# A change to a kernel

A Trainium2 kernel in raw Bass. Each change is traced through the code before it is run; then its result is given, and at the end why.

## The inputs

From the reference program:

~~~python
kernel_name = 'mk_adaln_d1_jaxref_r8_5775f3'
_drawn_inputs = setup_inputs
def setup_inputs(seed: int=0):
    np.random.seed(seed)
    _w = jnp.asarray
    def _L0_attn_setup():
        import jax, jax.numpy as jnp
        import numpy as np
        DT = 1.0
        N_HEAD = 16
        key = jax.random.key(seed)
        ks = jax.random.split(key, 10)
        B, T, D = (2, 256, 128)
        s = 1.0 / np.sqrt(D)
        return {'x': jax.random.normal(ks[0], (B, T, D), dtype=jnp.float32), 'Wq': jax.random.uniform(ks[1], (D, D), jnp.float32, -s, s), 'bq': jnp.zeros((D,), jnp.float32), 'Wk': jax.random.uniform(ks[2], (D, D), jnp.float32, -s, s), 'bk': jnp.zeros((D,), jnp.float32), 'Wv': jax.random.uniform(ks[3], (D, D), jnp.float32, -s, s), 'bv': jnp.zeros((D,), jnp.float32), 'Wo': jax.random.uniform(ks[4], (D, D), jnp.float32, -s, s), 'bo': jnp.zeros((D,), jnp.float32), 'alpha': jnp.float32(0.01)}
    _L0_attn_in = _L0_attn_setup()
    def _L0_ffn_setup():
        import jax, jax.numpy as jnp
        import numpy as np
        B, S, D = (2, 256, 128)
        E, K, F = (16, 2, 64)
        FS = 128
        key = jax.random.key(seed)
        ks = jax.random.split(key, 8)
        def w(k, shape, fan_in):
            return jax.random.normal(k, shape, jnp.float32) / np.sqrt(fan_in).astype(np.float32)
        return {'x': jax.random.normal(ks[0], (B, S, D), jnp.float32), 'Wr': w(ks[1], (D, E), D), 'Wg': w(ks[2], (E, D, F), D), 'Wu': w(ks[3], (E, D, F), D), 'Wd': w(ks[4], (E, F, D), F), 'Sg': w(ks[5], (D, FS), D), 'Su': w(ks[6], (D, FS), D), 'Sd': w(ks[7], (FS, D), FS)}
    _L0_ffn_in = _L0_ffn_setup()
    _L0_c = _w((lambda *s: np.random.randn(*s).astype(np.float32) * 0.05)(8, 128))
    _L0_wmod = _w((lambda *s: np.random.randn(*s).astype(np.float32) * 0.05)(128, 6 * 128) * 128 ** (-0.5))
    _d = {'L0_attn_x': _L0_attn_in['x'], 'L0_attn_Wq': _L0_attn_in['Wq'], 'L0_attn_bq': _L0_attn_in['bq'], 'L0_attn_Wk': _L0_attn_in['Wk'], 'L0_attn_bk': _L0_attn_in['bk'], 'L0_attn_Wv': _L0_attn_in['Wv'], 'L0_attn_bv': _L0_attn_in['bv'], 'L0_attn_Wo': _L0_attn_in['Wo'], 'L0_attn_bo': _L0_attn_in['bo'], 'L0_attn_alpha': _L0_attn_in['alpha'], 'L0_ffn_Wr': _L0_ffn_in['Wr'], 'L0_ffn_Wg': _L0_ffn_in['Wg'], 'L0_ffn_Wu': _L0_ffn_in['Wu'], 'L0_ffn_Wd': _L0_ffn_in['Wd'], 'L0_ffn_Sg': _L0_ffn_in['Sg'], 'L0_ffn_Su': _L0_ffn_in['Su'], 'L0_ffn_Sd': _L0_ffn_in['Sd'], 'L0_c': _L0_c, 'L0_wmod': _L0_wmod}
    _x0 = _d['L0_attn_x']
    _d['L0_attn_x'] = jax.random.normal(jax.random.fold_in(jax.random.key(seed), 1), (8, 256, 128), dtype=_x0.dtype)
    del _x0
    return _d
def setup_inputs(seed=0):
    import zlib
    import numpy as np
    out = dict(_drawn_inputs(seed))
    spreads = {'L0_attn_bq': (0.0, 0.8),
     'L0_attn_bk': (0.0, 0.8),
     'L0_attn_bv': (0.0, 0.564),
     'L0_attn_bo': (0.0, 0.313)}
    factors = {'L0_attn_Wq': 8.0,
     'L0_attn_Wk': 8.0,
     'L0_attn_Wv': 8.0,
     'L0_attn_Wo': 3.802,
     'L0_ffn_Wr': 3.323,
     'L0_ffn_Wg': 3.324,
     'L0_ffn_Wu': 3.144,
     'L0_ffn_Wd': 3.139}
    for name, (base, spread) in spreads.items():
        noise = np.random.default_rng([zlib.crc32(name.encode()), seed]).standard_normal(out[name].shape)
        drawn = base * np.exp(spread * noise) if base else spread * noise
        out[name] = jnp.asarray(drawn.astype(out[name].dtype))
    for name, factor in factors.items():
        out[name] = (out[name] * factor).astype(out[name].dtype)
    return out
~~~

## The kernel

This version passes the check below. Parts that the changes do not touch are left out, as marked.

~~~python
from contextlib import ExitStack
import numpy as np
import concourse.bass as bass
from concourse import mybir
F32 = mybir.dt.float32
F32R = mybir.dt.float32r
BF16 = mybir.dt.bfloat16
ALU = mybir.AluOpType
ACT = mybir.ActivationFunctionType
AX_X = mybir.AxisListType.X
P = 128
NB, SEQ, D = 8, 256, 128
HEADS, HD = 16, 8
E, FE, FS = 16, 64, 128
EPS = 1e-5
CHUNK = 512
NCHUNK = NB * SEQ // CHUNK
TT = CHUNK // P
BPC = CHUNK // SEQ
QUAD = 4
NG = HEADS // QUAD
STEPS = BPC * HEADS
QUADS = STEPS // QUAD
SLOTS = 4
# ... lines 25 to 31 left out
FR = 3
# ... lines 33 to 39 left out
W_Q, W_K, W_V, W_O = range(4)
B_Q, B_K, B_V, B_O = range(4)
SA, CA1, SB_, CB1, GA, GB = range(6)
GA_IN, SB_IN, CB_IN, GB_IN = range(2, 6)
def build(nc, x, c_t, w_first, v_first, w_attn, vecs, alpha, w_r, w_gu, w_d, w_mod, lag, ident, out):
    x_v = x.rearrange("(n p) d -> p n d", p=P)
    out_v = out.rearrange("(n p) d -> p n d", p=P)
    cw_dram = nc.dram_tensor("cw_dram", [NCHUNK, E, CHUNK], F32)
    with ExitStack() as ctx:
# ... lines 49 to 52 left out
        id_f = sb("id_f", [P, P])
        decay = sb("decay", [P, BPC, SEQ])
        alpha_sb, nalpha = sb("alpha_sb", [P, 1]), sb("nalpha", [P, 1])
        wa_sb = sb("wa_sb", [P, 4, D])
        vec_sb = sb("vec_sb", [P, 4])
        wf_sb, vf_sb = sb("wf_sb", [P, 2, P]), sb("vf_sb", [P, 2, 3])
# ... lines 59 to 67 left out
        mod_t = sb("mod_t", [P, 6, NB])
        gate_s, gate_m = sb("gate_s", [P, 2, NB]), sb("gate_m", [P, 2, NB])
        bo2, ga_bo = sb("bo2", [P, 1]), sb("ga_bo", [P, NB])
        nhalf, spare = sb("nhalf", [P, TT]), sb("spare", [P, TT])
        x_all = sb("x_all", [P, NCHUNK * TT, D])
        stats, mv, var_e, rstd = (sb("stats", [P, TT, 6]), sb("mv", [P, TT, 2]),
# ... lines 74 to 76 left out
        xn, xn2 = sb("xn", [P, TT, D]), sb("xn2", [P, TT, D])
        nmean, nmr = sb("nmean", [P, TT]), sb("nmr", [P, TT])
        nmean2, nmr2 = sb("nmean2", [P, TT]), sb("nmr2", [P, TT])
        h_t, h2_t = sb("h_t", [P, CHUNK]), sb("h2_t", [P, CHUNK])
# ... lines 81 to 83 left out
        qk_st = sb("qk_st", [P, 2, NG, CHUNK], F32R)
        v_one = sb("v_one", [P, 2, TT * HEADS * VW + 16])
        sc = sb("sc", [P, RING, BPC, SEQ])
        mx = sb("mx", [P, RING, BPC])
        pr = sb("pr", [P, RING, BPC, SEQ])
        o_t = sb("o_t", [P, 2, CHUNK])
        rsum = sb("rsum", [P, TT * QUAD, 2])
        attn = sb("attn", [P, TT * QUAD, NG, HD])
        attn_t, res_t = sb("attn_t", [P, CHUNK]), sb("res_t", [P, CHUNK])
# ... lines 93 to 95 left out
        ex, rz, zs = sb("ex", [P, TT, E]), sb("rz", [P, TT]), sb("zs", [P, TT])
        cw = sb("cw", [P, TT, E])
        cw_t = sb("cw_t", [E, CHUNK])
        cwb = sb("cwb", [P, ROUTED, CHUNK])
        gate_u = sb("gate_u", [P, 2, CHUNK])
        act = sb("act", [P, FR, CHUNK])
        act_hi = sb("act_hi", [P, FR, CHUNK], F32R)
        act_lo = sb("act_lo", [P, FR, CHUNK], F32R)
# ... lines 104 to 113 stand in the diff
            "h2t_ok h2hi_ok h2lo_ok r_done lg_ok top_ok fill_ok ls_ok struck_ok ex_ok zs_ok rz_ok em_ok "
            "cw_ok cwt_done cwt_ok cw_out "
            "gate_done up_done silu_done mul_done act_ok ahi_ok alo_ok down_done yt_ok yx_done "
            "y_added").split()}
        s_st = [sem(f"stacked{g}") for g in range(NG)]
        s_cwb = [sem(f"cwb_in{u}") for u in range(ROUTED)]
        s_out = sem("out_written")
        block = ctx.enter_context(nc.Block())
        def of_chunk(ap, c):
            return ap[:, c, :]
        def xs_of(c):
            return x_all[:, c * TT:c * TT + TT, :]
        def stack_slot(eng, g, slot):
            bq, bk = SLOT_BLOCKS[slot]
            eng.dma_start(qk_st[slot:P:SLOTS, :, g, :].bitcast(F32),
                          qk[32 * g:32 * g + 32, bq:bk + 1:bk - bq, :].bitcast(F32)).then_inc(s_st[g], 16)
        def seq_cols(b):
# ... lines 131 to 155 stand in the diff
                sp.dma_start(cw_dram[c], cw_t[:]).then_inc(s["cw_out"], 16)
            def weights_in(c, u):
                if c:
                    sp.wait_ge(s["mul_done"], (c - 1) * ROUTED + u + 1)
                for k in range(2):
                    e = 2 * u + k
                    sp.dma_start(cwb[k * FE:k * FE + FE, u, :],
                                 cw_dram[c, e:e + 1, :].to_broadcast([FE, CHUNK])).then_inc(s_cwb[u], 16)
# ... lines 164 to 168 left out
            sp.wait_ge(s["cw_out"], 16)
# ... lines 170 to 172 left out
            for c in range(NCHUNK):
                for u in range(ROUTED):
                    if c + 1 < NCHUNK:
                        if u == 0:
                            sp.wait_ge(s["cw_out"], 16 * (c + 2))
                        weights_in(c + 1, u)
                    if u == 5 and c:
                        sp.wait_ge(s["y_added"], c)
                        sp.dma_start(out_v[:, (c - 1) * TT:c * TT, :], xs_of(c - 1)).then_inc(s_out, 16)
# ... lines 182 to 184 left out
            sp.wait_ge(s["y_added"], c + 1)
            sp.dma_start(out_v[:, c * TT:c * TT + TT, :], xs_of(c)).then_inc(s_out, 16)
            sp.wait_ge(s_out, 16 * NCHUNK)
        @block.gpsimd
        def _(pool):
            nc.gpsimd.memset(nhalf[:], -0.5).then_inc(s["pool_init"], 1)
            nc.gpsimd.memset(lg[:], NEG).then_inc(s["lg_init"], 1)
            def rstd_of(c, mv_, var_, rstd_, nmean_, ready, mid, done, neg, shifted):
                pool.wait_ge(s[ready], c + 1)
                nc.gpsimd.tensor_scalar(var_[:], mv_[:, :, 1], 1.0, EPS, ALU.mult, ALU.add).then_inc(s[mid], 1)
                if c:
                    pool.wait_ge(s[shifted], c)
                nc.gpsimd.tensor_scalar(nmean_[:], mv_[:, :, 0], -1.0, None, ALU.mult).then_inc(s[neg], 1)
                pool.wait_ge(s[mid], c + 1)
                nc.gpsimd.tensor_tensor(rstd_[:], var_[:], nhalf[:], ALU.pow).then_inc(s[done], 1)
            def shift_of(c, nmean_, rstd_, nmr_, ready, mid, done):
                pool.wait_ge(s[ready], c + 1)
                pool.wait_ge(s[mid], c + 1)
                nc.gpsimd.tensor_tensor(nmr_[:], nmean_[:], rstd_[:], ALU.mult).then_inc(s[done], 1)
# ... lines 204 to 213 left out
            def negdiff(i, q):
                for n in range(QUAD * q, QUAD * q + QUAD):
# ... lines 216 to 227 left out
            pool.wait_ge(s["pool_init"], 1)
            nc.gpsimd.memset(v_one[:], 0.0).then_inc(s["pool_init"], 1)
            pool.wait_ge(s["pool_init"], 2)
            for k in range(2):
                cells = v_one[:, k, 0:TT * HEADS * VW].rearrange("p (a w) -> p a w", w=VW)
                nc.gpsimd.memset(cells[:, :, VD + HD:VD + HD + 1], 1.0).then_inc(s["vone_ok"], 1)
# ... lines 234 to 236 left out
            for i in range(NCHUNK):
                for u in range(NU):
                    pool.wait_ge(s["ahi_ok"], i * NU + u + 1)
                    nc.gpsimd.tensor_tensor(act_lo[:, u % FR, :], act[:, u % FR, :],
                                            act_hi[:, u % FR, :].bitcast(F32), ALU.subtract).then_inc(s["alo_ok"], 1)
# ... lines 242 to 246 left out
        def _(act_e):
            def affine(dst, src, at, scale, bias):
                return nc.scalar.activation(dst, src, ACT.Identity, bias=bias[:, at:at + 1],
                                            scale=scale[:, at:at + 1])
            def h1(c):
                act_e.wait_ge(s["lnt_done"], c + 1)
                for b in range(BPC):
                    last = affine(h_t[:, seq_cols(b)], ps_m[:, seq_cols(b)], c * BPC + b,
                                  mod_t[:, CA1, :], mod_t[:, SA, :])
                last.then_inc(s["h_ok"], 1)
            def xn_of(c, rstd_, nmr_, dst, ready, done, tiles=range(TT)):
                act_e.wait_ge(s[ready], c + 1)
                for t in tiles:
                    last = nc.scalar.activation(dst[:, t, :], x_all[:, c * TT + t, :], ACT.Identity,
                                                bias=nmr_[:, t:t + 1], scale=rstd_[:, t:t + 1])
                if tiles[-1] == TT - 1:
                    last.then_inc(s[done], 1)
            def qk_hi_of(c, i, ps):
                act_e.wait_ge(s["qk_mm"], c * 2 + i + 1)
                if c and i == 0:
                    act_e.wait_ge(s_st[NG - 1], c * STACK)
                nc.scalar.activation(qk[:, (Q_HI, K_HI)[i], :], ps[:], ACT.Identity,
                                     bias=vec_sb[:, (B_Q, B_K)[i]:(B_Q, B_K)[i] + 1],
                                     scale=1.0).then_inc(s["qk_hi_ok"], 1)
            def v_take(c, ps):
                act_e.wait_ge(s["v_mm"], c + 1)
                if c > 1:
                    act_e.wait_ge(s["pv_done"], (c - 1) * QUADS)
                cells = v_one[:, c % 2, 0:TT * HEADS * VW].rearrange("p (a w) -> p a w", w=VW)
                nc.scalar.activation(cells[:, :, VD:VD + HD], ps[:].rearrange("p (a d) -> p a d", d=HD),
                                     ACT.Copy).then_inc(s["v_ok"], 1)
            def out_t(c, k):
                act_e.wait_ge(s["pv_done"], c * QUADS + 4 * k + 4)
                if 2 * c + k >= 2:
                    act_e.wait_ge(s["c_done"], 2 * c + k - 1)
                nc.scalar.activation(o_t[:, k, :], ps_o[:], ACT.Copy).then_inc(s["ot_ok"], 1)
            def exps(i, q, half):
                for n in range(QUAD * q + PAIR * half, QUAD * q + PAIR * half + PAIR):
                    act_e.wait_ge(s["t_done"], i * STEPS + n + 1)
                    if n % QUAD == 0 and (i or n >= RING):
                        act_e.wait_ge(s["pv_done"], i * QUADS + n // QUAD - 1)
                    nc.scalar.activation(pr[:, n % RING, :, :].rearrange("p a b -> p (a b)"), ps_t[n % 2][:],
                                         ACT.Exp, scale=-1.0).then_inc(s["exp_done"], 1)
            def attn_take(c):
                act_e.wait_ge(s["at_done"], c + 1)
                nc.scalar.activation(attn_t[:], ps_m[:], ACT.Copy).then_inc(s["at_ok"], 1)
            def gated(c):
                act_e.wait_ge(s["wo_done"], c + 1)
# ... lines 295 to 297 left out
            def h2(c, parts=(0, 1)):
                act_e.wait_ge(s["ln2t_done"], c + 1)
                for k in parts:
                    dst, done = ((h2_t[:], "h2t_ok"), (of_chunk(h2_hi, c), "h2hi_ok"))[k]
# ... lines 302 to 304 left out
                    last.then_inc(s[done], 1)
            def router_exp(c):
                act_e.wait_ge(s["ls_ok"], c + 1)
                nc.scalar.activation(ex[:], ex[:], ACT.Exp).then_inc(s["ex_ok"], 1)
            def weights_take(c):
                act_e.wait_ge(s["cwt_done"], c + 1)
                if c:
                    act_e.wait_ge(s["cw_out"], 16 * c)
                nc.scalar.activation(cw_t[:], ps_m[0:E, :], ACT.Copy).then_inc(s["cwt_ok"], 1)
            def split(k):
                if k == 0:
                    act_e.wait_ge(s["ld_ffn"], 48)
                nc.scalar.activation(wgu_hi[:, k, :, :], wgu_sb[:, k, :, :], ACT.Copy)
                nc.scalar.activation(wd_hi[:, k, :], wd_sb[:, k, :], ACT.Copy).then_inc(s["whi_ok"], 1)
            def early(i, q):
# ... lines 320 to 322 left out
                if q == 5 and not last:
                    qk_hi_of(i + 1, 1, ps_m)
            def late(i, q):
# ... lines 326 to 330 left out
                if q == 2 and nxt:
                    h1(i + 1)
                if q == 3 and nxt:
                    qk_hi_of(i + 1, 0, ps_m)
# ... lines 335 to 342 left out
                if q == 6 and nxt:
                    v_take(i + 1, ps_m)
                if q == (7 if nxt else 5) and i > 1:
                    weights_take(i - 2)
            def chunk(i):
                prev, nxt = i > 0, i < NCHUNK - 1
                for q in range(QUADS):
# ... lines 350 to 361 left out
                    if q == 1 and nxt:
                        xn_of(i + 1, rstd, nmr, xn, "nmr_ok", "xn_ok")
                    if q == 3 and i > 1:
                        router_exp(i - 2)
                    if not prev:
                        for k in SPLITS[q]:
                            split(k)
            act_e.wait_ge(s["ld_mod"], 32)
# ... lines 370 to 388 stand in the diff
            exps(NCHUNK - 1, QUADS - 1, 0)
            exps(NCHUNK - 1, QUADS - 1, 1)
            router_exp(NCHUNK - 2)
            def upper(i, u):
                act_e.wait_ge(s["act_ok"], i * NU + u + 1)
                if i or u >= FR:
                    act_e.wait_ge(s["down_done"], i * NU + u + 1 - FR)
                nc.scalar.activation(act_hi[:, u % FR, :], act[:, u % FR, :], ACT.Copy).then_inc(s["ahi_ok"], 1)
            def y_gated(c):
                act_e.wait_ge(s["down_done"], c * NU + NU)
                for b in range(BPC):
                    at = c * BPC + b
                    last = nc.scalar.activation(y_t[:, seq_cols(b)], ps_y[c % 2][:, seq_cols(b)], ACT.Identity,
                                                scale=mod_t[:, GB, at:at + 1])
                last.then_inc(s["yt_ok"], 1)
            c = NCHUNK - 1
            for i in range(NCHUNK):
                for u in range(NU):
                    act_e.wait_ge(s["gate_done"], i * NU + u + 1)
# ... lines 408 to 411 left out
                    else:
                        if n > 1:
                            act_e.wait_ge(s["act_ok"], n - 1)
# ... lines 415 to 443 left out
        def _(dve):
            def ln_stats(c, st, sem_st):
                for t in range(TT):
                    last = nc.vector.bn_stats(st[:, t, :], x_all[:, c * TT + t, :])
                last.then_inc(s[sem_st], 1)
            def ln_mean(c, st, mv_, sem_st, sem_mv):
                dve.wait_ge(s[sem_st], c + 1)
                for t in range(TT):
                    last = nc.vector.bn_aggr(mv_[:, t, :], st[:, t, :])
                last.then_inc(s[sem_mv], 1)
            def ln_apply0():
                dve.wait_ge(s["rstd_ok"], 1)
# ... lines 456 to 461 stand in the diff
                bias = vec_sb[:, (B_Q, B_K)[i]:(B_Q, B_K)[i] + 1]
                nc.vector.scalar_tensor_tensor(qk[:, (Q_LO, K_LO)[i], :], ps[:], bias,
                                               qk[:, (Q_HI, K_HI)[i], :].bitcast(F32), ALU.add,
                                               ALU.subtract).then_inc(s["qk_lo_ok"], 1)
            def norm(c, k):
                heads = ps_m[:].rearrange("p (a w) -> p a w", w=VW)[:, :, 0:2 * VD].rearrange(
                    "p a (l w) -> p a l w", l=2)
                dve.wait_ge(s["c_done"], 2 * c + k + 1)
                nc.vector.reciprocal(rsum[:], heads[:, :, :, HD]).then_inc(s["rs_ok"], 1)
# ... lines 471 to 473 left out
                nc.vector.tensor_tensor(attn[:, :, 2 * k:2 * k + 2, :], heads[:, :, :, 0:HD],
                                        rsum[:].unsqueeze(3).to_broadcast([P, TT * QUAD, 2, HD]),
                                        ALU.mult).then_inc(s["norm_ok"], 1)
            def residual(c):
                dve.wait_ge(s["rx_done"], c + 1)
                nc.vector.tensor_tensor(xs_of(c), xs_of(c), ps_m[:].rearrange("p (t d) -> p t d", t=TT),
                                        ALU.add).then_inc(s["x2_ok"], 1)
                dve.wait_ge(s["x2_ok"], c + 1)
            def h2_lo_of(c):
                dve.wait_ge(s["h2hi_ok"], c + 1)
                nc.vector.tensor_tensor(of_chunk(h2_lo, c), h2_t[:], of_chunk(h2_hi, c).bitcast(F32),
                                        ALU.subtract).then_inc(s["h2lo_ok"], 1)
            def r_take(c):
                dve.wait_ge(s["r_done"], c + 1)
                nc.vector.tensor_copy(lg[:, :, 0:E],
                                      ps_m[:, 0:TT * E].rearrange("p (t e) -> p t e", t=TT)).then_inc(s["lg_ok"], 1)
# ... lines 490 to 494 left out
            def r_shift(c):
                dve.wait_ge(s["top_ok"], c + 1)
                nc.vector.tensor_tensor(ex[:], lg[:, :, 0:E], top8[:, :, 0:1].to_broadcast([P, TT, E]),
                                        ALU.subtract).then_inc(s["ls_ok"], 1)
# ... lines 499 to 506 left out
            def r_sum(c):
                dve.wait_ge(s["ex_ok"], c + 1)
                nc.vector.tensor_reduce(zs[:], ex[:], AX_X, ALU.add).then_inc(s["zs_ok"], 1)
# ... lines 510 to 512 left out
            def r_keep(c):
                dve.wait_ge(s["struck_ok"], c + 1)
                nc.vector.scalar_tensor_tensor(cw[:], struck[:, :, 0:E], HUGE, ex[:], ALU.is_ge,
                                               ALU.mult).then_inc(s["em_ok"], 1)
            def r_weight(c):
                dve.wait_ge(s["em_ok"], c + 1)
                dve.wait_ge(s["rz_ok"], c + 1)
                nc.vector.tensor_tensor(cw[:], cw[:], rz[:].unsqueeze(2).to_broadcast([P, TT, E]),
                                        ALU.mult).then_inc(s["cw_ok"], 1)
            def head(i, n):
                dve.wait_ge(s["s_done"], i * STEPS + n + 1)
                if i or n >= RING:
                    dve.wait_ge(s["t_done"], i * STEPS + n - RING + 1)
                for t in range(BPC):
                    last = nc.vector.tensor_tensor_reduce(
                        sc[:, n % RING, t, :], ps_s[n % SB][:, t * SEQ:t * SEQ + SEQ], decay[:, t, :],
                        1.0, NEG, ALU.mult, ALU.max, mx[:, n % RING, t:t + 1])
                last.then_inc(s["ttr_done"], 1)
# ... lines 531 to 542 left out
            def split(k):
                dve.wait_ge(s["whi_ok"], k + 1)
                nc.vector.tensor_tensor(wgu_lo[:, k, :, :], wgu_sb[:, k, :, :],
                                        wgu_hi[:, k, :, :].bitcast(F32), ALU.subtract)
                nc.vector.tensor_tensor(wd_lo[:, k, :], wd_sb[:, k, :], wd_hi[:, k, :].bitcast(F32),
                                        ALU.subtract).then_inc(s["wlo_ok"], 1)
            def early(i, q):
                if q == 2 and i:
                    norm(i - 1, 1)
                if q == 4 and i < NCHUNK - 1:
                    qk_lo_of(i + 1, 0, ps_m)
# ... lines 554 to 557 left out
            def late(i, q):
                prev, nxt = i > 0, i < NCHUNK - 1
                if q == 0 and nxt:
                    if not prev:
                        dve.wait_ge(s["ld_x"], 16)
                    ln_stats(i + 1, stats, "stats_ok")
                    ln_mean(i + 1, stats, mv, "stats_ok", "mv_ok")
                if q == 5 and nxt:
                    qk_lo_of(i + 1, 1, ps_m)
                if q == (6 if nxt else 4) and prev:
                    ln_stats(i - 1, stats2, "stats2_ok")
# ... lines 569 to 580 left out
                        route_c(i - 2)
            def chunk(i):
                for q in range(1 if i == 0 else 0, QUADS):
                    head(i, QUAD * q)
                    early(i, q)
                    for n in range(QUAD * q + 1, QUAD * q + QUAD):
                        head(i, n)
                    late(i, q)
# ... lines 589 to 608 stand in the diff
            nc.vector.tensor_scalar(gate_s[:], gate_s[:], -1.0, None, ALU.add).then_inc(s["gate_b"], 1)
            dve.wait_ge(s["gate_b"], 2)
# ... lines 611 to 633 stand in the diff
            late(0, 0)
            for i in range(NCHUNK):
                chunk(i)
            def y_add(c):
                dve.wait_ge(s["yx_done"], c + 1)
                nc.vector.tensor_tensor(xs_of(c), xs_of(c), ps_x[:].rearrange("p (t d) -> p t d", t=TT),
                                        ALU.add).then_inc(s["y_added"], 1)
            c = NCHUNK - 1
            for i in range(NCHUNK):
                for u in range(NU):
# ... lines 644 to 646 left out
                    if u < ROUTED:
                        dve.wait_ge(s_cwb[u], 32 * (i + 1))
                        nc.vector.tensor_tensor(gate_u[:, n % 2, :], up[:], cwb[:, u, :],
                                                ALU.mult).then_inc(s["mul_done"], 1)
# ... lines 651 to 654 left out
                    nc.vector.tensor_tensor(act[:, r, :], gate_u[:, n % 2, :], (gate if u < ROUTED else up)[:],
                                            ALU.mult).then_inc(s["act_ok"], 1)
                    if i and u == 5:
                        y_add(i - 1)
                    if i == 0:
# ... lines 660 to 665 left out
                        if u == 5:
                            ln_stats(c, stats2, "stats2_ok")
# ... lines 668 to 679 left out
        def _(pe):
            def mm(o, l, r, start=True, stop=True, check=True, transpose=False):
                return nc.tensor.matmul(o, l, r, start=start, stop=stop, skip_group_check=not check,
                                        is_transpose=transpose or None)
            def transpose4(dst, src):
                for t in range(TT):
                    last = mm(dst[:, t * P:t * P + P], src[:, t, :], id_f[:], transpose=True)
# ... lines 687 to 689 left out
            def lnt(c):
                pe.wait_ge(s["xn_ok"], c + 1)
                transpose4(ps_m, xn).then_inc(s["lnt_done"], 1)
            def project(c, i, ps):
                pe.wait_ge(s["h_ok"], c + 1)
                mm(ps[:], wa_sb[:, (W_Q, W_K)[i], :], h_t[:]).then_inc(s["qk_mm"], 1)
            def project_v(c, ps):
                pe.wait_ge(s["h_ok"], c + 1)
                for t in range(TT):
                    last = mm(ps[:, t * P:t * P + P], h_t[:, t * P:t * P + P], wa_sb[:, W_V, :])
                last.then_inc(s["v_mm"], 1)
# ... lines 701 to 707 stand in the diff
                    pe.wait_ge(s["ttr_done"], i * STEPS + QUAD * q)
                for t in range(BPC):
                    for j in range(QUAD):
                        rows, q0 = slice(32 * j, 32 * j + 32), b * SEQ + t * P
                        last = mm(ps_s[j][:, t * SEQ:t * SEQ + SEQ], qk_st[rows, 0, g, q0:q0 + P],
                                  qk_st[rows, 1, g, b * SEQ:b * SEQ + SEQ])
                        if t == BPC - 1:
                            last.then_inc(s["s_done"], 1)
            def turn(i, q, half):
                for n in range(QUAD * q + PAIR * half, QUAD * q + PAIR * half + PAIR):
                    pe.wait_ge(s["nd_done"], i * STEPS + n + 1)
                    if i or n >= 2:
                        pe.wait_ge(s["exp_done"], i * STEPS + n - 1)
                    for kt in range(BPC):
                        for qt in range(BPC):
                            at = kt * SEQ + qt * P
                            last = mm(ps_t[n % 2][:, at:at + P], sc[:, n % RING, qt, kt * P:kt * P + P], id_f[:],
                                      transpose=True)
                    last.then_inc(s["t_done"], 1)
            def values(i, q):
                g, b = q // BPC, q % BPC
# ... lines 729 to 735 stand in the diff
                    for j in range(QUAD):
                        cell = (((b * BPC + kt) * NG + g) * QUAD + j) * VW + VD * (1 - g % 2)
                        last = mm(ps_o[VW * j:VW * j + VW, b * SEQ:b * SEQ + SEQ],
                                  v_one[:, i % 2, cell:cell + VW], pr[:, (QUAD * q + j) % RING, kt, :],
                                  start=q % 4 == 0 and kt == 0, stop=q % 4 == 3 and kt == BPC - 1, check=False)
                last.then_inc(s["pv_done"], 1)
            def by_token(c, k):
                pe.wait_ge(s["ot_ok"], 2 * c + k + 1)
                transpose4(ps_m, o_t[:, k, :].rearrange("p (t k) -> p t k", t=TT)).then_inc(s["c_done"], 1)
            def attn_turn(c):
                pe.wait_ge(s["norm_ok"], 2 * c + 2)
                transpose4(ps_m, attn[:].rearrange("p (t j) g d -> p t (j g d)", t=TT)).then_inc(s["at_done"], 1)
            def project_o(c):
                pe.wait_ge(s["at_ok"], c + 1)
                mm(ps_m[:], wa_sb[:, W_O, :], attn_t[:]).then_inc(s["wo_done"], 1)
            def res_turn(c):
                pe.wait_ge(s["rt_ok"], c + 1)
                transpose4(ps_m, tiles(res_t)).then_inc(s["rx_done"], 1)
            def ln2t(c):
                pe.wait_ge(s["xn2_ok"], c + 1)
                transpose4(ps_m, xn2).then_inc(s["ln2t_done"], 1)
            def router(c):
                pe.wait_ge(s["h2t_ok"], c + 1)
                pe.wait_ge(s["h2hi_ok"], c + 1)
                for t in range(TT):
                    last = mm(ps_m[:, t * E:t * E + E], h2_t[:, t * P:t * P + P], wr_sb[:])
                last.then_inc(s["r_done"], 1)
            def weights_turn(c):
                pe.wait_ge(s["cw_ok"], c + 1)
                for t in range(TT):
                    last = mm(ps_m[0:E, t * P:t * P + P], cw[:, t, :], id_f[:], transpose=True)
                last.then_inc(s["cwt_done"], 1)
            def early(i, q):
# ... lines 769 to 775 left out
                if q == 3 and i:
                    if nxt:
                        pe.wait_ge(s["h_ok"], i + 2)
# ... lines 779 to 781 left out
                if q == 5 and nxt:
                    if i:
                        pe.wait_ge(s["rt_ok"], i)
                    else:
                        pe.wait_ge(s["qk_lo_ok"], 3)
                    project(i + 1, 1, ps_m)
                if q == 6 and i:
                    if nxt:
                        pe.wait_ge(s["qk_lo_ok"], 2 * i + 4)
# ... lines 791 to 794 left out
                if q == 7 and nxt:
                    pe.wait_ge(s["v_ok"], i + 2)
                    by_token(i, 0)
            def late(i, q):
# ... lines 799 to 807 left out
                if q == 2 and nxt:
                    if i:
                        pe.wait_ge(s["norm_ok"], 2 * i)
                    else:
                        pe.wait_ge(s["qk_lo_ok"], 2)
                    lnt(i + 1)
                if q == 3 and nxt:
                    if i:
                        pe.wait_ge(s["at_ok"], i)
                    project(i + 1, 0, ps_m)
# ... lines 818 to 830 left out
                if q == 4 and i and nxt:
                    pe.wait_ge(s["qk_lo_ok"], 2 * i + 3)
                    project_o(i - 1)
                if q == 6 and nxt:
                    if i:
                        pe.wait_ge(s["x2_ok"], i)
                    else:
                        pe.wait_ge(s["qk_lo_ok"], 4)
                    project_v(i + 1, ps_m)
                if q == 7 and i > 1 and nxt:
                    pe.wait_ge(s["norm_ok"], 2 * i + 1)
# ... lines 842 to 854 stand in the diff
                        values(i, q - 2)
                    elif i:
                        values(i - 1, QUADS - 2 + q)
                    late(i, q)
                    if q:
# ... lines 860 to 865 stand in the diff
                last = mm(ps_s[0][:, k * NB:k * NB + NB], wmod_sb[:, m, :], silu_c[:])
            last.then_inc(s["modt_mm"], 1)
            pe.wait_ge(s["ld_mod_b"], 16)
            for k, m in enumerate((SB_IN, CB_IN, GA_IN, GB_IN)):
# ... lines 870 to 887 stand in the diff
            values(NCHUNK - 1, QUADS - 2)
            turn(NCHUNK - 1, QUADS - 1, 1)
            pe.wait_ge(s["wlo_ok"], NU)
            def part(i, u, half, done):
                dst, hi, lo = ps_gu[(2 * (i * NU + u) + half) % GU], of_chunk(h2_hi, i), of_chunk(h2_lo, i)
                mm(dst[:], wgu_hi[:, u, half, :], hi, stop=False)
                mm(dst[:], wgu_lo[:, u, half, :], hi, start=False, stop=False)
                mm(dst[:], wgu_hi[:, u, half, :], lo, start=False).then_inc(s[done], 1)
            def down(i, u):
# ... lines 897 to 899 left out
                hi, lo = act_hi[:, u % FR, :], act_lo[:, u % FR, :]
                mm(ps_y[i % 2][:], wd_hi[:, u, :], hi, start=u == 0, stop=False, check=False)
                mm(ps_y[i % 2][:], wd_lo[:, u, :], hi, start=False, stop=False, check=False)
                mm(ps_y[i % 2][:], wd_hi[:, u, :], lo, start=False, stop=u == NU - 1, check=False).then_inc(s["down_done"], 1)
# ... lines 904 to 952 left out
def kernel(**inputs):
# ... lines 954 to 965 left out
    feature, slot = rows // 32 * HD + rows % 32 // SLOTS, rows % SLOTS
# ... lines 967 to 974 left out
    lag = np.abs(tok[:, None] - tok[None, :]).astype(np.float32).reshape(BPC, P, SEQ).transpose(1, 0, 2)
# ... lines 976 to 990 left out
~~~

## The check

Each version is built for the chip and then run in the instruction-level simulator with its race detector on. The run must end, and the outputs must be finite and agree with the reference within bounds. A version can fail by a data race, a semaphore race, a deadlock, NaN or inf, wrong values, a read of memory that it has not written, or a refusal by the build. The simulator fills memory that was never written with NaN and refuses most reads of bytes that still belong to an earlier tile.

## Change 1, to the kernel above

~~~diff
--- before.py
+++ after.py
@@ -104,10 +104,11 @@
         y_t = res_t
         bank = [ctx.enter_context(nc.psum_tensor(f"bank{i}", [P, CHUNK], F32)) for i in range(8)]
         ps_s, ps_t, ps_o, ps_m = bank[0:SB], bank[SB:SB + 2], bank[6], bank[7]
+        ps_first = (*ps_t, ps_m, ps_o)
         ps_gu, ps_y, ps_x = bank[0:GU], bank[GU:GU + 2], bank[6]
         s = {n: sem(n) for n in (
-            "ld_x0 ld_x ld_mod ld_mod_b ld_first ld_attn ld_decay ld_ffn nalpha_ok decay_raw decay_ok silu_ok modt_mm modt_ok modb_mm modb_ok "
-            "first_mm first_hi first_ok bo_mm bo_ok gate_a gate_b gate_c gate_ok gabo_ok vone_ok pool_init lg_init whi_ok wlo_ok "
+            "ld_x0 ld_x0b ld_x ld_mod ld_mod_b ld_first ld_attn ld_decay ld_ffn nalpha_ok decay_raw decay_ok silu_ok modt_mm modt_ok modb_mm modb_ok "
+            "xn_a lnt_a h_a warm_ok first_mm first_hi first_ok bo_mm bo_ok gate_a gate_b gate_c gate_ok gabo_ok vone_ok pool_init lg_init whi_ok wlo_ok "
             "stats_ok mv_ok vare_ok rstd_ok nmean_ok nmr_ok xn_ok lnt_done h_ok qk_mm qk_hi_ok qk_lo_ok v_mm v_ok "
             "s_done ttr_done nd_done t_done exp_done pv_done ot_ok c_done rs_ok norm_ok "
             "at_done at_ok wo_done rt_ok rx_done x2_ok stats2_ok mv2_ok vare2_ok rstd2_ok nmean2_ok nmr2_ok xn2_ok ln2t_done "
@@ -131,25 +132,32 @@
             return slice(b * SEQ, b * SEQ + SEQ)
         @block.sync
         def _(sp):
-            sp.dma_start(x_all[:, 0:TT, :], x_v[:, 0:TT, :]).then_inc(s["ld_x0"], 16)
+            for b, done in enumerate(("ld_x0", "ld_x0b")):
+                sp.dma_start(x_all[:, BPC * b:BPC * b + BPC, :], x_v[:, BPC * b:BPC * b + BPC, :]).then_inc(s[done], 16)
             for ap, dram in ((ct_sb[:], c_t), (wmod_sb[:, SA:CA1 + 1, :], w_mod[:, SA:CA1 + 1, :])):
                 sp.dma_start(ap, dram).then_inc(s["ld_mod"], 16)
             sp.dma_start(wmod_sb[:, GA_IN:, :], w_mod[:, GA_IN:, :]).then_inc(s["ld_mod_b"], 16)
             for ap, dram in ((id_f[:], ident), (wf_sb[:], w_first), (vf_sb[:], v_first)):
                 sp.dma_start(ap, dram).then_inc(s["ld_first"], 16)
+            for ap, dram in ((decay[:], lag), (alpha_sb[:], alpha.to_broadcast([P, 1]))):
+                sp.dma_start(ap, dram).then_inc(s["ld_decay"], 16)
             for ap, dram in ((wa_sb[:], w_attn), (vec_sb[:], vecs)):
                 sp.dma_start(ap, dram).then_inc(s["ld_attn"], 16)
-            for ap, dram in ((decay[:], lag), (alpha_sb[:], alpha.to_broadcast([P, 1]))):
-                sp.dma_start(ap, dram).then_inc(s["ld_decay"], 16)
             sp.dma_start(x_all[:, TT:, :], x_v[:, TT:, :]).then_inc(s["ld_x"], 16)
             for ap, dram in ((wr_sb[:], w_r), (wgu_sb[:], w_gu), (wd_sb[:], w_d)):
                 sp.dma_start(ap, dram).then_inc(s["ld_ffn"], 16)
             def stack(c, g):
-                if g == (0 if c else 1):
-                    sp.wait_ge(s["qk_lo_ok"], c * 2 + 2)
                 if c:
+                    if g == 0:
+                        sp.wait_ge(s["qk_lo_ok"], c * 2 + 2)
                     sp.wait_ge(s["s_done"], (c - 1) * STEPS + 8 * g + 8)
-                for slot in range(SLOTS):
+                    for slot in range(SLOTS):
+                        stack_slot(sp, g, slot)
+                    return
+                for slot, (done, count) in ((0, ("qk_hi_ok", 2)), (2, ("qk_lo_ok", 1)),
+                                            (1, ("qk_lo_ok", 2)), (3, ("qk_lo_ok", 2))):
+                    if g == 1:
+                        sp.wait_ge(s[done], count)
                     stack_slot(sp, g, slot)
             def weights_out(c):
                 sp.wait_ge(s["cwt_ok"], c + 1)
@@ -370,19 +378,25 @@
             nc.scalar.activation(silu_c[:], ct_sb[:], ACT.Silu).then_inc(s["silu_ok"], 1)
             act_e.wait_ge(s["pool_init"], 1)
             nc.scalar.activation(spare[:], nhalf[:], ACT.Exp)
+            def first_hi(b):
+                for k in range(2):
+                    act_e.wait_ge(s["first_mm"], 2 * b + k + 1)
+                    nc.scalar.activation(act_hi[:, k, seq_cols(b)], ps_first[2 * b + k][:, 0:SEQ], ACT.Identity,
+                                         bias=vf_sb[:, k, 2:3], scale=vf_sb[:, k, 1:2]).then_inc(s["first_hi"], 1)
             act_e.wait_ge(s["modt_ok"], 2)
-            h1(0)
+            for b, (ready, done) in enumerate((("lnt_a", "h_a"), ("lnt_done", "h_ok"))):
+                act_e.wait_ge(s[ready], 1)
+                affine(h_t[:, seq_cols(b)], ps_first[2 + b][:, 0:SEQ], b, mod_t[:, CA1, :],
+                       mod_t[:, SA, :]).then_inc(s[done], 1)
+            first_hi(0)
             act_e.wait_ge(s["ld_decay"], 32)
             act_e.wait_ge(s["nalpha_ok"], 1)
             nc.scalar.activation(decay[:], decay[:], ACT.Exp, scale=nalpha[:, 0:1]).then_inc(s["decay_raw"], 1)
-            for k in range(2):
-                act_e.wait_ge(s["first_mm"], k + 1)
-                nc.scalar.activation(act_hi[:, k, :], ps_t[k][:], ACT.Identity, bias=vf_sb[:, k, 2:3],
-                                     scale=vf_sb[:, k, 1:2]).then_inc(s["first_hi"], 1)
-            qk_hi_of(0, 0, ps_m)
-            qk_hi_of(0, 1, ps_o)
+            first_hi(1)
+            qk_hi_of(0, 0, ps_t[0])
+            qk_hi_of(0, 1, ps_t[1])
             act_e.wait_ge(s["vone_ok"], 2)
-            v_take(0, ps_t[0])
+            v_take(0, ps_m)
             act_e.wait_ge(s["gabo_ok"], 1)
             for i in range(NCHUNK):
                 chunk(i)
@@ -456,6 +470,8 @@
                 for t in range(TT):
                     last = nc.vector.tensor_scalar(xn[:, t, :], x_all[:, t, :], mv[:, t, 0:1], rstd[:, t:t + 1],
                                                    ALU.subtract, ALU.mult)
+                    if t == BPC - 1:
+                        last.then_inc(s["xn_a"], 1)
                 last.then_inc(s["xn_ok"], 1)
             def qk_lo_of(c, i, ps):
                 dve.wait_ge(s["qk_hi_ok"], c * 2 + i + 1)
@@ -589,20 +605,45 @@
                     if i == 0:
                         for k in SPLITS[q - 1]:
                             split(k)
-            dve.wait_ge(s["ld_x0"], 16)
-            ln_stats(0, stats, "stats_ok")
+            nc.vector.memset(attn_t[:, 0:P], 0.0).then_inc(s["warm_ok"], 1)
+            for t in range(TT):
+                if t % BPC == 0:
+                    dve.wait_ge(s["ld_x0b" if t else "ld_x0"], 16)
+                last = nc.vector.bn_stats(stats[:, t, :], x_all[:, t, :])
+            last.then_inc(s["stats_ok"], 1)
             ln_mean(0, stats, mv, "stats_ok", "mv_ok")
             dve.wait_ge(s["modt_mm"], 1)
             nc.vector.tensor_copy(mod_t[:, SA, :], ps_s[0][:, 0:NB]).then_inc(s["modt_ok"], 1)
             nc.vector.tensor_scalar(mod_t[:, CA1, :], ps_s[0][:, NB:2 * NB], 1.0, None, ALU.add).then_inc(s["modt_ok"], 1)
             ln_apply0()
-            dve.wait_ge(s["ld_decay"], 32)
-            nc.vector.tensor_scalar(nalpha[:], alpha_sb[:], -1.0, None, ALU.mult).then_inc(s["nalpha_ok"], 1)
             dve.wait_ge(s["modb_mm"], 1)
             nc.vector.tensor_copy(mod_t[:, SB_, :], ps_s[1][:, 0:NB]).then_inc(s["modb_ok"], 1)
             nc.vector.tensor_scalar(mod_t[:, CB1, :], ps_s[1][:, NB:2 * NB], 1.0, None, ALU.add).then_inc(s["modb_ok"], 1)
             gate = mod_t[:, GA:GB + 1, :]
             nc.vector.tensor_copy(gate, ps_s[1][:, 2 * NB:4 * NB].rearrange("p (m b) -> p m b", m=2)).then_inc(s["gate_a"], 1)
+            dve.wait_ge(s["ld_decay"], 32)
+            nc.vector.tensor_scalar(nalpha[:], alpha_sb[:], -1.0, None, ALU.mult).then_inc(s["nalpha_ok"], 1)
+            def first_lo(b, k):
+                dve.wait_ge(s["first_hi"], 2 * b + k + 1)
+                nc.vector.scalar_tensor_tensor(qk_st[:, k, 0, seq_cols(b)], ps_first[2 * b + k][:, 0:SEQ], vf_sb[:, k, 0:1],
+                                               act_hi[:, k, seq_cols(b)].bitcast(F32), ALU.add,
+                                               ALU.subtract).then_inc(s["first_ok"], 1)
+            first_lo(0, 0)
+            first_lo(0, 1)
+            dve.wait_ge(s["decay_raw"], 1)
+            nc.vector.tensor_scalar(decay[:], decay[:], float(HD) ** -0.5, None, ALU.mult).then_inc(s["decay_ok"], 1)
+            dve.wait_ge(s["lg_init"], 1)
+            dve.wait_ge(s["decay_ok"], 1)
+            head(0, 0)
+            first_lo(1, 0)
+            first_lo(1, 1)
+            head(0, 1)
+            qk_lo_of(0, 0, ps_t[0])
+            head(0, 2)
+            qk_lo_of(0, 1, ps_t[1])
+            dve.wait_ge(s["bo_mm"], 1)
+            nc.vector.tensor_tensor(bo2[:], ps_o[:, 0:1], vec_sb[:, B_O:B_O + 1], ALU.add).then_inc(s["bo_ok"], 1)
+            head(0, 3)
             dve.wait_ge(s["gate_a"], 1)
             nc.vector.tensor_scalar(gate_s[:], gate, 0.0, 2.0, ALU.is_ge, ALU.mult).then_inc(s["gate_b"], 1)
             dve.wait_ge(s["gate_b"], 1)
@@ -611,23 +652,6 @@
             nc.vector.tensor_tensor(gate_m[:], gate, gate_s[:], ALU.mult).then_inc(s["gate_c"], 1)
             dve.wait_ge(s["gate_c"], 1)
             nc.vector.scalar_tensor_tensor(gate, gate_m[:], 0.25, gate_s[:], ALU.max, ALU.mult).then_inc(s["gate_ok"], 1)
-            for k in range(2):
-                dve.wait_ge(s["first_hi"], k + 1)
-                nc.vector.scalar_tensor_tensor(qk_st[:, k, 0, :], ps_t[k][:], vf_sb[:, k, 0:1],
-                                               act_hi[:, k, :].bitcast(F32), ALU.add,
-                                               ALU.subtract).then_inc(s["first_ok"], 1)
-            dve.wait_ge(s["bo_mm"], 1)
-            nc.vector.tensor_tensor(bo2[:], ps_s[2][:, 0:1], vec_sb[:, B_O:B_O + 1], ALU.add).then_inc(s["bo_ok"], 1)
-            dve.wait_ge(s["decay_raw"], 1)
-            nc.vector.tensor_scalar(decay[:], decay[:], float(HD) ** -0.5, None, ALU.mult).then_inc(s["decay_ok"], 1)
-            dve.wait_ge(s["lg_init"], 1)
-            dve.wait_ge(s["decay_ok"], 1)
-            head(0, 0)
-            qk_lo_of(0, 0, ps_m)
-            head(0, 1)
-            qk_lo_of(0, 1, ps_o)
-            for n in range(2, QUAD):
-                head(0, n)
             dve.wait_ge(s["bo_ok"], 1)
             dve.wait_ge(s["gate_ok"], 1)
             nc.vector.tensor_scalar(ga_bo[:], mod_t[:, GA, :], bo2[:, 0:1], None, ALU.mult).then_inc(s["gabo_ok"], 1)
@@ -701,7 +725,7 @@
             def scores(i, q):
                 g, b = q // BPC, q % BPC
                 if i == 0 and g == 0:
-                    pe.wait_ge(s["first_ok"], 2)
+                    pe.wait_ge(s["first_ok"], 2 * b + 2)
                 elif b == 0:
                     pe.wait_ge(s_st[g], (i if g == 0 else i + 1) * STACK)
                 if i or q:
@@ -729,7 +753,7 @@
                 pe.wait_ge(s["exp_done"], i * STEPS + QUAD * q + QUAD)
                 if q == 0:
                     pe.wait_ge(s["v_ok"], i + 1)
-                    pe.wait_ge(s["qk_lo_ok"], 2)
+                    pe.wait_ge(s["bo_ok"], 1)
                 if q % 4 == 0 and (i or q):
                     pe.wait_ge(s["ot_ok"], 2 * i + q // 4)
                 for kt in range(BPC):
@@ -842,13 +866,15 @@
                     weights_turn(i - 2)
             def chunk(i):
                 for q in range(QUADS):
+                    if i == 0 and q == 1:
+                        pe.wait_ge(s["qk_lo_ok"], 2)
+                        turn(0, 0, 0)
                     if i or q:
                         scores(i, q)
                     early(i, q)
                     if q:
-                        if i == 0 and q == 1:
-                            pe.wait_ge(s["v_ok"], 1)
-                        turn(i, q - 1, 0)
+                        if i or q > 1:
+                            turn(i, q - 1, 0)
                     elif i:
                         turn(i - 1, QUADS - 1, 0)
                     if q > 1:
@@ -860,6 +886,9 @@
                         turn(i, q - 1, 1)
                     elif i:
                         turn(i - 1, QUADS - 1, 1)
+            pe.wait_ge(s["warm_ok"], 1)
+            for k in range(10):
+                mm(ps_o[:, 0:P], attn_t[:, 0:P], attn_t[:, 0:P])
             pe.wait_ge(s["ld_mod"], 32)
             pe.wait_ge(s["silu_ok"], 1)
             for k, m in enumerate((SA, CA1)):
@@ -870,18 +899,28 @@
                 last = mm(ps_s[1][:, k * NB:k * NB + NB], wmod_sb[:, m, :], silu_c[:])
             last.then_inc(s["modb_mm"], 1)
             pe.wait_ge(s["ld_first"], 48)
-            lnt(0)
+            for b, (ready, done) in enumerate((("xn_a", "lnt_a"), ("xn_ok", "lnt_done"))):
+                pe.wait_ge(s[ready], 1)
+                for t in range(BPC * b, BPC * b + BPC):
+                    last = mm(ps_first[2 + b][:, t % BPC * P:t % BPC * P + P], xn[:, t, :], id_f[:], transpose=True)
+                last.then_inc(s[done], 1)
+            def first(b, k):
+                mm(ps_first[2 * b + k][:, 0:SEQ], wf_sb[:, k, :], h_t[:, seq_cols(b)]).then_inc(s["first_mm"], 1)
+            pe.wait_ge(s["h_a"], 1)
+            first(0, 0)
+            first(0, 1)
             pe.wait_ge(s["h_ok"], 1)
-            for k in range(2):
-                mm(ps_t[k][:], wf_sb[:, k, :], h_t[:]).then_inc(s["first_mm"], 1)
+            first(1, 0)
+            pe.wait_ge(s["modt_ok"], 2)
+            pe.wait_ge(s["gate_a"], 1)
+            scores(0, 0)
+            first(1, 1)
             pe.wait_ge(s["ld_attn"], 32)
-            mm(ps_s[2][:, 0:1], wa_sb[:, W_O, :], vec_sb[:, B_V:B_V + 1]).then_inc(s["bo_mm"], 1)
-            project(0, 0, ps_m)
-            project(0, 1, ps_o)
-            pe.wait_ge(s["gate_a"], 1)
-            pe.wait_ge(s["bo_ok"], 1)
-            scores(0, 0)
-            project_v(0, ps_t[0])
+            project(0, 0, ps_t[0])
+            project(0, 1, ps_t[1])
+            pe.wait_ge(s["first_ok"], 4)
+            mm(ps_o[:, 0:1], wa_sb[:, W_O, :], vec_sb[:, B_V:B_V + 1]).then_inc(s["bo_mm"], 1)
+            project_v(0, ps_m)
             for i in range(NCHUNK):
                 chunk(i)
             turn(NCHUNK - 1, QUADS - 1, 0)
~~~

### Trace

1. Inventory of the diff.
- Names: `ps_first` = (bank 4, bank 5, bank 7, bank 6) if SB = 4. New semaphores are `ld_x0b`, `xn_a`, `lnt_a`, `h_a`, `warm_ok`.
- SP: the load of x tiles 0..3 is split in two, the decay load goes ahead of the attention weights, and `stack(0, 1)` waits per slot.
- ACT: h_t is built in halves, `first_hi(b)` works by half, Q/K high parts come from `ps_t`, and V comes from `ps_m`.
- DVE: memset of `attn_t`, split statistics, `xn_a`, `first_lo(b, k)` interleaved with heads, bo2 from `ps_o`, and the gate arithmetic later.
- PE: ten warm matmuls into `ps_o`, LN transposes into `ps_m`/`ps_o`, a new order of first/scores/project, `first_ok` at 2b + 2, `bo_ok` in `values`, and `turn(0,0,0)` ahead of `scores(0,1)`.

2. SP loads. b = 0 fills tiles 0:2 on `ld_x0`, b = 1 fills 2:4 on `ld_x0b`. The statistics wait at t = 0 for the first and at t = 2 for the second, each at the full 16. `ln_apply0` follows on DVE. Each transfer has its own semaphore, so partial counts cannot mix. The decay and attention loads keep separate totals of 32 each.

3. Could `stack(0, 1)` read a qk block too early? Slot 0 waits `qk_hi_ok` 2, so both high blocks exist. Slot 2 adds `qk_lo_ok` 1, which is Q_LO. Slots 1 and 3 wait for 2, so all blocks exist. This is right if slot 0 is (Q_HI, K_HI) and slot 2 is (Q_LO, K_HI); `SLOT_BLOCKS` is left out. Groups 2 and 3 follow on SP after those waits. For c > 0 the waits are the old ones: `qk_lo_ok` 2c + 2 at g = 0 and `s_done` per group.

4. Warm matmuls. DVE writes `attn_t[:, 0:P]` and PE waits `warm_ok` 1 before reading it. Both operands are [128,128] float32 SBUF and the output is 128 columns of bank 6. The later writer `attn_take` waits `at_done`, which PE raises long after these reads. Bank 6 next gets PE transposes, and the Trainium skill's tensor engine page has matmuls complete in program order.

5. LN transposes. `xn_a` rises at t = 1 and `xn_ok` at t = 3. For b = 0, tiles 0,1 go to `ps_m` columns 0..255; for b = 1, tiles 2,3 go to `ps_o` columns 0..255. ACT waits `lnt_a`, reads `ps_m`, writes h_t 0..255 and raises `h_a`; then `lnt_done`, `ps_o`, h_t 256..511, `h_ok`. PE writes `ps_o` while ACT reads `ps_m`: different banks. `xn` is next rewritten by ACT in `xn_of(1)`, after ACT has waited both transpose counts.

6. The `first` products.
- first(0,0) and first(0,1) write banks 4 and 5 after `h_a`, reading h_t columns 0..255 only.
- first(1,0) writes `ps_m` after `h_ok`; ACT's read there ended at `h_a`.
- first(1,1) writes `ps_o`, whose ACT read ended at `h_ok`.
- `first_mm` runs 1,2,3,4, and `first_hi` waits for 2b + k + 1 = 1,2,3,4.
- DVE waits `first_hi` with the same number before reading the same bank, so ACT and DVE never share it at once.

7. scores(0,0) waits `first_ok` 2, so Q and K columns 0..255 of group 0 are in `qk_st`. first_lo(1,·) writes columns 256..511 meanwhile: disjoint. Banks 0 and 1 held the modulation products; `modt_ok` 2 and `gate_a` 1 close DVE's reads of them. Bank 2 no longer holds bo, so dropping `bo_ok` there is sound. scores(0,1) waits `first_ok` 4 and `ttr_done` 4.

8. Does project(0,0) overwrite bank 4 while first_lo reads it? PE passed `first_ok` 2 inside scores(0,0), and that count covers DVE's reads of banks 4 and 5, each after ACT's read. bo's product into `ps_o` and `project_v` into `ps_m` come after `first_ok` 4, which closes the reads of banks 6 and 7. The weights have `ld_attn` 32 ahead of them.

9. Who protects banks 4 and 5 from turn(0,0,0)? PE waits `qk_lo_ok` 2 first. DVE raises that after qk_lo_of(0,1), each low part following its ACT high part. n = 0 uses bank 4 and n = 1 bank 5, so both are free. At q = 1 the ordinary call is skipped only for i = 0, so each turn runs once; `t_done` stays 1,2 there and the second half gives 3,4.

10. The removed `v_ok` wait at q = 1. V used to sit in bank 4 and now sits in bank 7. The first printed PE writer of bank 7 in chunk 0 is `lnt(1)` in late(0,2). Ahead of it at q = 2 comes values(0,0), which waits `v_ok` 1. Lines 769-775 and 799-807 are left out; the printed lines show no earlier writer. h_t is rewritten by `h1(1)` on ACT only after `v_take(0)` waited `v_mm` 1, so PE is finished with it.

11. Bank 6 before values(0,0): its last reader is bo2's add, which raises `bo_ok` 1, the new wait. The replaced `qk_lo_ok` wait guarded K in bank 6, which no longer lives there. The start flags at q = 0, kt = 0 still clear the bank in each quadrant j, so the earlier use leaves no partial sum.

12. Deadlock hunt.
- DVE: statistics, modt, apply, modb, gate_a, nalpha, first_lo(0,·), decay_ok, head 0, first_lo(1,·), head 1, qk_lo 0, head 2, qk_lo 1, bo2, head 3.
- ACT: h halves, first_hi(0), decay exp, first_hi(1), qk_hi 0 and 1, v_take.
- PE: modulation, transposes, first(0,·), first(1,0), scores, first(1,1), project twice, `first_ok` 4, bo, V.
- scores needs first_lo(0,·), which needs only first_hi(0). ACT's decay exp needs nalpha, ahead of first_lo on DVE. `first_ok` 4 needs decay_raw, head 0 and first_mm 4, all issued earlier. No edge points back.
- turn(0,0,0) needs `nd_done` 2, from heads 0 and 1. Pool's startup order is partly left out, but those heads precede anything PE issues in the chunk.

13. Same-engine hazards on DVE. The decay scaling is followed by a wait on `decay_ok` before head 0. bo2 feeds `ga_bo` after `bo_ok`, and each gate step waits its own count. `gate_a` is waited before the gate reads. `act_hi` halves are read only after `first_hi`. Operands of first_lo are [128,256] with one PSUM tensor input and all start at partition 0, which is legal.

14. Last trips. For i > 0 the order of `turn` and `values` is as before; `first_ok` is not used, and the `bo_ok` 1 wait is already met. `y_t` is `res_t`, not `attn_t`, so the warm tile has no alias.

15. Weighing. No fault was found. The riskiest new access is V in `ps_m`, closed by `pe.wait_ge(s["v_ok"], i + 1)` in values(0,0) ahead of `lnt(1)`. Remaining doubt lies in the unseen slot table, which the early slot 2 transfer depends on. The forecast is that the version passes.

Verdict before the run: it passes the check (chance of passing: 88 in 100).

### Result

The version passed the check. It also gave the right result on a Trainium2 chip.

## Why change 1 passed

A near version failed with a data race:

~~~text
PsumBankConflict: PSUM bank conflict (core 0): Activation READ(bank7) and the earlier PE WRITE(bank7) both use PSUM bank 7, partitions 0-31, and nothing orders them: the earlier instruction is PE instruction #20 and engine Activation is only synchronized with PE instructions through #18.
Prior Instruction I-2561 :  PE Matmult out=[dt.float32@bank7_set+384:[[512, 128], [1, 128]]] in=[dt.float32@id_f_set:[[128, 128], [1, 128]], dt.float32@xn_set+384:[[512, 128], [1, 128]]] start_tensor_calc=True stop_tensor_calc=True is_transpose=True tile_size=(128, 128) tile_position=(0, 0)  update:S[lnt_done]++1
[cut]
~~~

From that version to this one (the hunks that bear on the fault; 5 others are left out):

~~~diff
--- before.py
+++ after.py
@@ -105,4 +105,5 @@
         bank = [ctx.enter_context(nc.psum_tensor(f"bank{i}", [P, CHUNK], F32)) for i in range(8)]
         ps_s, ps_t, ps_o, ps_m = bank[0:SB], bank[SB:SB + 2], bank[6], bank[7]
+        ps_first = (*ps_t, ps_m, ps_o)
         ps_gu, ps_y, ps_x = bank[0:GU], bank[GU:GU + 2], bank[6]
         s = {n: sem(n) for n in (
@@ -381,10 +382,10 @@
                 for k in range(2):
                     act_e.wait_ge(s["first_mm"], 2 * b + k + 1)
-                    nc.scalar.activation(act_hi[:, k, seq_cols(b)], ps_t[k][:, seq_cols(b)], ACT.Identity,
+                    nc.scalar.activation(act_hi[:, k, seq_cols(b)], ps_first[2 * b + k][:, 0:SEQ], ACT.Identity,
                                          bias=vf_sb[:, k, 2:3], scale=vf_sb[:, k, 1:2]).then_inc(s["first_hi"], 1)
             act_e.wait_ge(s["modt_ok"], 2)
             for b, (ready, done) in enumerate((("lnt_a", "h_a"), ("lnt_done", "h_ok"))):
                 act_e.wait_ge(s[ready], 1)
-                affine(h_t[:, seq_cols(b)], ps_m[:, seq_cols(b)], b, mod_t[:, CA1, :],
+                affine(h_t[:, seq_cols(b)], ps_first[2 + b][:, 0:SEQ], b, mod_t[:, CA1, :],
                        mod_t[:, SA, :]).then_inc(s[done], 1)
             first_hi(0)
@@ -625,5 +626,5 @@
             def first_lo(b, k):
                 dve.wait_ge(s["first_hi"], 2 * b + k + 1)
-                nc.vector.scalar_tensor_tensor(qk_st[:, k, 0, seq_cols(b)], ps_t[k][:, seq_cols(b)], vf_sb[:, k, 0:1],
+                nc.vector.scalar_tensor_tensor(qk_st[:, k, 0, seq_cols(b)], ps_first[2 * b + k][:, 0:SEQ], vf_sb[:, k, 0:1],
                                                act_hi[:, k, seq_cols(b)].bitcast(F32), ALU.add,
                                                ALU.subtract).then_inc(s["first_ok"], 1)
@@ -901,8 +903,8 @@
                 pe.wait_ge(s[ready], 1)
                 for t in range(BPC * b, BPC * b + BPC):
-                    last = mm(ps_m[:, t * P:t * P + P], xn[:, t, :], id_f[:], transpose=True)
+                    last = mm(ps_first[2 + b][:, t % BPC * P:t % BPC * P + P], xn[:, t, :], id_f[:], transpose=True)
                 last.then_inc(s[done], 1)
             def first(b, k):
-                mm(ps_t[k][:, seq_cols(b)], wf_sb[:, k, :], h_t[:, seq_cols(b)]).then_inc(s["first_mm"], 1)
+                mm(ps_first[2 * b + k][:, 0:SEQ], wf_sb[:, k, :], h_t[:, seq_cols(b)]).then_inc(s["first_mm"], 1)
             pe.wait_ge(s["h_a"], 1)
             first(0, 0)
~~~

The startup now lets ACT read one half while PE still writes the other. ACT waits `lnt_a`, then reads the first transposed half. PE goes on with the `xn_ok` half without waiting for that read. The halves sit in different banks, through `ps_first[2 + b]`: bank 7 for b = 0 and bank 6 for b = 1.

The near version wrote all four transposes with `mm(ps_m[:, t * P:t * P + P], ...)` and ACT read `ps_m[:, seq_cols(b)]`. The columns were disjoint but the bank was the same. The message names PE #20, which writes bank 7 at +384 and updates `lnt_done`. ACT was synchronized only through #18. Ten warm matmuls, two plus four modulation products and the transposes make #18 the t = 1 transpose, the one that raises `lnt_a`, and #20 the t = 3 one.

The rule is in the message and in the Trainium skill's PSUM page: two engines on one bank and 32-partition quadrant must be ordered, whatever the columns. In the kernel before the change, one `lnt_done` after all four transposes ordered them.

The near version's `ps_t[k][:, seq_cols(b)]` products likely had the same fault, with first(1,0) entering bank 4 without a wait for the readers of first(0,0) (not run). Here that product goes to bank 7, after `h_ok`.

The trace in hindsight. Step 5 decided it: "PE writes `ps_o` while ACT reads `ps_m`: different banks". Step 6 does the same for the `first` products and step 8 closes the reuse of banks 4 and 5. Step 3 rests on the left-out `SLOT_BLOCKS`, step 10 on unseen `early` and `late` lines, step 11 on the unprinted `VW`, and step 12 on Pool lines left out. The pass settles these doubts for the simulator, and the separate chip run gave the right result. Step 15 ranks V in `ps_m` as the riskiest access; the near run shows that the half-wise transposes of step 5 were at least as delicate.

To carry over. When a whole-tile handoff through PSUM between PE and another engine is split into halves with a semaphore each, check that the halves do not share a PSUM bank and 32-partition quadrant or that the second write is ordered after the first read; disjoint columns of one bank are not enough.
